# Softmax denominator sums: new split of the key tiles between the Vector engine and GpSimd, with the partial sums merged on GpSimd before the ones-matmul

A Trainium2 kernel in raw Bass, reviewed for correctness before it was run.

## The reference

~~~python
import numpy as np
import jax
import jax.numpy as jnp
def _softmax(x, axis=-1):
    return jax.nn.softmax(x, axis=axis)
def _gelu(x):
    return jax.nn.gelu(x, approximate=True)
def _silu(x):
    return jax.nn.silu(x)
def _sigmoid(x):
    return jax.nn.sigmoid(x)
def _layernorm(x, axis=-1, eps=1e-05):
    m = jnp.mean(x, axis=axis, keepdims=True)
    v = jnp.var(x, axis=axis, keepdims=True)
    return (x - m) / jnp.sqrt(v + eps)
def _scatter_add(tgt, idx, src, axis=0):
    return tgt.at[idx].add(src)
def _segment_sum(src, seg, n):
    return jax.ops.segment_sum(src, seg, n)
kernel_name = 'mk_seq_preln_d1_jaxref_r8_87dfdf'
def setup_inputs(seed: int=0):
    np.random.seed(seed)
    _w = jnp.asarray
    def _L0_attn_setup():
        import jax, jax.numpy as jnp
        import numpy as np
        B, N, D = (4, 256, 128)
        H, HD = (16, 64)
        MAX_SEQ = 512
        INNER = H * HD
        def _rope_tables(n, head_dim):
            inv_freq = 1.0 / 10000.0 ** (jnp.arange(0, head_dim, 2, dtype=jnp.float32) / head_dim)
            pos = jnp.arange(n, dtype=jnp.float32)
            ang = pos[:, None] * inv_freq[None, :]
            return (jnp.sin(ang), jnp.cos(ang))
        key = jax.random.key(seed)
        ks = jax.random.split(key, 5)
        s = 0.02
        return {'x': jax.random.normal(ks[0], (B, N, D), dtype=jnp.float32), 'ln_gamma': jnp.ones((D,), jnp.float32), 'ln_beta': jnp.zeros((D,), jnp.float32), 'w_qkv': jax.random.normal(ks[1], (D, 3 * INNER), dtype=jnp.float32) * s, 'w_out': jax.random.normal(ks[2], (INNER, D), dtype=jnp.float32) * s, 'b_out': jnp.zeros((D,), jnp.float32)}
    _L0_attn_in = _L0_attn_setup()
    def _L0_ffn_setup():
        import jax, jax.numpy as jnp
        import numpy as np
        BLOCK = 16
        _GRID = jnp.array([0.0, 0.5, 1.0, 1.5, 2.0, 3.0, 4.0, 6.0], dtype=jnp.float32)
        _MID = jnp.array([0.25, 0.75, 1.25, 1.75, 2.5, 3.5, 5.0], dtype=jnp.float32)
        def fp4_quant_dequant(x):
            shape = x.shape
            xb = x.reshape(shape[:-1] + (shape[-1] // BLOCK, BLOCK))
            scale = jnp.max(jnp.abs(xb), axis=-1, keepdims=True) / 6.0
            scale = jnp.maximum(scale, jnp.float32(1e-12))
            xn = xb / scale
            idx = jnp.searchsorted(_MID, jnp.abs(xn))
            q = _GRID[idx] * jnp.sign(xn) * scale
            return q.reshape(shape)
        def fp4_linear(x, w):
            xq = fp4_quant_dequant(x)
            wq = fp4_quant_dequant(w)
            return jnp.einsum('bsk,nk->bsn', xq, wq)
        key = jax.random.key(seed)
        k1, k2, k3, k4 = jax.random.split(key, 4)
        H, I = (128, 352)
        x = jax.random.normal(k1, (4, 512, H), dtype=jnp.float32)
        w_gate = jax.random.normal(k2, (I, H), dtype=jnp.float32) * 0.02
        w_up = jax.random.normal(k3, (I, H), dtype=jnp.float32) * 0.02
        w_down = jax.random.normal(k4, (H, I), dtype=jnp.float32) * 0.02
        return {'x': x, 'w_gate': w_gate, 'w_up': w_up, 'w_down': w_down}
    _L0_ffn_in = _L0_ffn_setup()
    _d = {'L0_attn_x': _L0_attn_in['x'], 'L0_attn_ln_gamma': _L0_attn_in['ln_gamma'], 'L0_attn_ln_beta': _L0_attn_in['ln_beta'], 'L0_attn_w_qkv': _L0_attn_in['w_qkv'], 'L0_attn_w_out': _L0_attn_in['w_out'], 'L0_attn_b_out': _L0_attn_in['b_out'], 'L0_ffn_w_gate': _L0_ffn_in['w_gate'], 'L0_ffn_w_up': _L0_ffn_in['w_up'], 'L0_ffn_w_down': _L0_ffn_in['w_down']}
    _x0 = _d['L0_attn_x']
    _d['L0_attn_x'] = jax.random.normal(jax.random.fold_in(jax.random.key(seed), 1), (4, 1024, 128), dtype=_x0.dtype)
    del _x0
    return _d
def reference(L0_attn_x, L0_attn_ln_gamma, L0_attn_ln_beta, L0_attn_w_qkv, L0_attn_w_out, L0_attn_b_out, L0_ffn_w_gate, L0_ffn_w_up, L0_ffn_w_down):
    def _L0_attn_ref(x, ln_gamma, ln_beta, w_qkv, w_out, b_out):
        import jax, jax.numpy as jnp
        import numpy as np
        B, N, D = (4, 256, 128)
        H, HD = (16, 64)
        MAX_SEQ = 512
        INNER = H * HD
        def _rope_tables(n, head_dim):
            inv_freq = 1.0 / 10000.0 ** (jnp.arange(0, head_dim, 2, dtype=jnp.float32) / head_dim)
            pos = jnp.arange(n, dtype=jnp.float32)
            ang = pos[:, None] * inv_freq[None, :]
            return (jnp.sin(ang), jnp.cos(ang))
        b, n, d = x.shape
        mu = jnp.mean(x, axis=-1, keepdims=True)
        var = jnp.var(x, axis=-1, keepdims=True)
        xn = (x - mu) / jnp.sqrt(var + 1e-05) * ln_gamma + ln_beta
        qkv = xn @ w_qkv
        q, k, v = jnp.split(qkv, 3, axis=-1)
        def to_heads(t):
            return t.reshape(b, n, H, HD).transpose(0, 2, 1, 3)
        q, k, v = (to_heads(q), to_heads(k), to_heads(v))
        sin, cos = _rope_tables(n, HD)
        sin = sin[None, None]
        cos = cos[None, None]
        half = HD // 2
        def rotate(t):
            t1, t2 = (t[..., :half], t[..., half:])
            return jnp.concatenate([t1 * cos - t2 * sin, t2 * cos + t1 * sin], axis=-1)
        qr, kr = (rotate(q), rotate(k))
        scale = HD ** (-0.5)
        scores = jnp.einsum('bhid,bhjd->bhij', qr, kr) * scale
        probs = jax.nn.softmax(scores, axis=-1)
        out = jnp.einsum('bhij,bhjd->bhid', probs, v)
        out = out.transpose(0, 2, 1, 3).reshape(b, n, INNER)
        return out @ w_out + b_out
    def _L0_ffn_ref(x, w_gate, w_up, w_down):
        import jax, jax.numpy as jnp
        import numpy as np
        BLOCK = 16
        _GRID = jnp.array([0.0, 0.5, 1.0, 1.5, 2.0, 3.0, 4.0, 6.0], dtype=jnp.float32)
        _MID = jnp.array([0.25, 0.75, 1.25, 1.75, 2.5, 3.5, 5.0], dtype=jnp.float32)
        def fp4_quant_dequant(x):
            shape = x.shape
            xb = x.reshape(shape[:-1] + (shape[-1] // BLOCK, BLOCK))
            scale = jnp.max(jnp.abs(xb), axis=-1, keepdims=True) / 6.0
            scale = jnp.maximum(scale, jnp.float32(1e-12))
            xn = xb / scale
            idx = jnp.searchsorted(_MID, jnp.abs(xn))
            q = _GRID[idx] * jnp.sign(xn) * scale
            return q.reshape(shape)
        def fp4_linear(x, w):
            xq = fp4_quant_dequant(x)
            wq = fp4_quant_dequant(w)
            return jnp.einsum('bsk,nk->bsn', xq, wq)
        gate = fp4_linear(x, w_gate)
        y = fp4_linear(x, w_up)
        h = jax.nn.silu(gate) * y
        return fp4_linear(h, w_down)
    x = L0_attn_x
    x = x + _L0_attn_ref(_layernorm(x, axis=-1), L0_attn_ln_gamma, L0_attn_ln_beta, L0_attn_w_qkv, L0_attn_w_out, L0_attn_b_out)
    x = x + _L0_ffn_ref(_layernorm(x, axis=-1), L0_ffn_w_gate, L0_ffn_w_up, L0_ffn_w_down)
    return x
_drawn_inputs = setup_inputs
def setup_inputs(seed=0):
    import zlib
    import numpy as np
    out = dict(_drawn_inputs(seed))
    spreads = {'L0_attn_ln_gamma': (1.0, 0.6),
     'L0_attn_ln_beta': (0.0, 0.473),
     'L0_attn_b_out': (0.0, 0.1)}
    factors = {'L0_attn_w_qkv': 3.289,
     'L0_attn_w_out': 3.333,
     'L0_ffn_w_gate': 5.669,
     'L0_ffn_w_up': 5.512,
     'L0_ffn_w_down': 5.537}
    for name, (base, spread) in spreads.items():
        noise = np.random.default_rng([zlib.crc32(name.encode()), seed]).standard_normal(out[name].shape)
        drawn = base * np.exp(spread * noise) if base else spread * noise
        out[name] = jnp.asarray(drawn.astype(out[name].dtype))
    for name, factor in factors.items():
        out[name] = (out[name] * factor).astype(out[name].dtype)
    return out
~~~

## The kernel before

This version passed the check below.

Parts that the change does not touch are left out, as marked.

~~~python
import itertools
from contextlib import ExitStack
import numpy as np
import concourse.bass as bass
from concourse import mybir
F32 = mybir.dt.float32
F32R = mybir.dt.float32r
I32 = mybir.dt.int32
ALU = mybir.AluOpType
ACT = mybir.ActivationFunctionType
AX = mybir.AxisListType
PART = 128
BATCH, TOKENS, D = 4, 1024, 128
HEADS, HD = 16, 64
INNER = HEADS * HD
FFN = 352
BLOCK = 16
EPS = 1e-5
SCALE = HD ** -0.5
TILES = BATCH * TOKENS // PART
TPB = TOKENS // PART
PPB = HEADS // 2
PAIRS = BATCH * PPB
JT = TOKENS // PART
CH = 512
RING = 8
STEPS = 2 * JT
HALF = TPB // 2
SETS = 3
COPIED = (0, 4, 6, 8, 12, 14)
FIRST_KEYS = 2
KEY_ORDER = (0, 1, 4, 5, 2, 3, 6, 7)
KEY_AT = (6, 7, 0, 1, 2, 3, 4, 5)
KEY_COLS = TOKENS + 2 * PART
QUARTER = CH // 2
KSL = [(0, 128), (128, 128), (256, FFN - 256)]
GT = 4
GROUPS = TILES // GT
ROUND_C = 1.5 * 2.0 ** 22
TIES_DOWN = 1.0 - 2.0 ** -22
EXPONENT = 0x7F800000
RSQRT_SEED = 0x5F3759DF
def wait(engine, semaphore, value):
    if value > 0:
        engine.wait_ge(semaphore, value)
def each(scale, blocks):
    return scale[:, 0:blocks].unsqueeze(2).broadcast_to([PART, blocks, BLOCK])
def block_program(nc, ctx, x_d, gamma_d, beta_d, wqkv_d, wout_d, bout_d, wg_d, wu_d, wd_d,
                  cos_d, sin_d, ident_d, sums_d, recips_d, out_d):
    def sb(name, shape, dt=F32):
        return ctx.enter_context(nc.sbuf_tensor(name, shape, dt))
    def sem(name):
        return ctx.enter_context(nc.semaphore(name))
# ... lines 54 to 57 left out
    ident = sb("ident", [PART, PART])
    ones = sb("ones", [PART, HD])
    gamma = sb("gamma", [PART, 1])
    beta = sb("beta", [PART, 1])
# ... lines 62 to 107 left out
    W_COLS = 6 * D + FFN
# ... lines 109 to 116 left out
    st = [ctx.enter_context(nc.psum_tensor(f"st{i}", [PART, 2, CH], F32)) for i in range(2)]
    mx = ctx.enter_context(nc.psum_tensor("mx", [PART, 2, CH], F32))
    ms = ctx.enter_context(nc.psum_tensor("ms", [PART, CH], F32))
    po = ctx.enter_context(nc.psum_tensor("po", [PART, CH], F32))
# ... lines 121 to 154 left out
    UNITS = (
# ... lines 156 to 169 left out
    def copies_before(N, u):
        return len(COPIED) * (N - 1) + sum(n < u for n in COPIED) if N > 0 else 0
    def copied(N, u):
        return N > 0 and u in COPIED
    def key_at(tile):
        return bass.ts(KEY_AT[tile], PART)
    FIRST, LAST_P = -2, PAIRS
    def batch_unit(P, d):
        if P % PPB == 5 and P < PAIRS - PPB and d in (3, 4):
            return [("X", P // PPB + 1, d - 3)]
        if P % PPB in (5, 6) and PPB < P < PAIRS and d == 7:
            return [("Y", 2 * (P // PPB - 1) + P % PPB - 5, 0)]
        return []
    def units_at(P, d):
        if P == -2:
            return [("K", 0, d)] if d < 4 else [("V", 0, 0), ("V", 0, 1)] if d == 4 else []
        if P == -1:
            return [[("K", 1, 0)], [("K", 1, 1)], [("K", 1, 2)], [("B", 0, 0)], [("K", 1, 3)], [], [], []][d]
        return [(kind, target(P, kind, u), u) for kind, u in UNITS[d]
                if 0 <= target(P, kind, u) < PAIRS] + batch_unit(P, d)
    def unit_bank(L, u):
        return (ms, po, mx[:, 0], mx[:, 1])[u] if L == 0 else ms
    order = [unit for P in range(FIRST, LAST_P + 1) for d in range(JT) for unit in units_at(P, d)]
    order += [("Y", GROUPS - 2, 0), ("Y", GROUPS - 1, 0)]
    order_of = {unit: n for n, unit in enumerate(order)}
    def filled(engine, unit):
        engine.wait_ge(ms_full, order_of[unit] + 1)
    def read_out(engine, unit):
        engine.wait_ge(ms_free, order_of[unit] + 1)
    def keys_added(P, c):
        return (JT - FIRST_KEYS - 1) * (2 * P + c)
    ATTENTION_ROWS = slice(TPB, TILES)
    def batch_rows(b):
        return slice(b * TPB, (b + 1) * TPB)
    def over_pairs(pair, after={}):
        for P in range(FIRST, LAST_P + 1):
            pair(P)
            if P in after:
                after[P]()
    def over_groups(group, after={}):
        for g in range(GROUPS):
            group(g, g % 2)
            if g in after:
                after[g]()
    def present(P):
        return 0 <= P < PAIRS
    block = ctx.enter_context(nc.Block())
    @block.sync
    def _(sp):
# ... lines 219 to 231 left out
        def load_pair(X):
            w_at = (X % PPB) * PART
            if X >= 2:
                filled(sp, ("V", X - 2, 1))
                filled(sp, ("K", X - 2, 3))
            sp.dma_start(wqkv[:, X % 2, :, :],
# ... lines 238 to 264 left out
        def pair(P):
            F, L = P - 1, P + 2
# ... lines 267 to 292 left out
            sp.dma_start(out_d[g * GT:(g + 1) * GT, :, :].rearrange("t p d -> p t d"),
                         resid[:, g * GT:(g + 1) * GT, :]).then_inc(stored, 16)
        sp.wait_ge(stored, 16 * GROUPS)
    @block.gpsimd
    def _(pool):
        nc.gpsimd.memset(ones[:, :], 1.0)
        nc.gpsimd.memset(maxcol[:, :, :], 0.0)
        nc.gpsimd.memset(one_rows[:, :].bitcast(F32), 0.0)
        nc.gpsimd.memset(w_raw[:, :], 0.0).then_inc(const_done, 1)
        pool.wait_ge(const_done, 1)
        for a in range(2):
            nc.gpsimd.memset(one_rows[HD * a:HD * a + HALF, :].bitcast(F32), 1.0).then_inc(one_rows_done, 1)
        pool.wait_ge(one_rows_done, 2)
        def add_step(P, i):
            c, jt = i // JT, i % JT
            if jt <= FIRST_KEYS:
                return
            wait(pool, exp_done, STEPS * P + i + 1)
            if jt == FIRST_KEYS + 1:
                if P > 0:
                    filled(pool, ("S", P - 1, c))
                first = probs[:, (STEPS * P + i - 1) % RING]
            else:
                pool.wait_ge(key_sum, keys_added(P, c) + jt - FIRST_KEYS - 1)
                first = psum_keys[:, c]
            nc.gpsimd.tensor_tensor(psum_keys[:, c], first, probs[:, (STEPS * P + i) % RING], ALU.add)\
              .then_inc(key_sum, 1)
        chain = [0]
        def link(ins):
            ins.then_inc(pool_step, 1)
            chain[0] += 1
            pool.wait_ge(pool_step, chain[0])
        def round_and_scale(val, exp, scale, blocks):
            b3 = val.rearrange("p (b k) -> p b k", k=BLOCK)
            link(nc.gpsimd.tensor_tensor(val, val, exp, ALU.add))
            link(nc.gpsimd.tensor_tensor(val, val, exp, ALU.subtract))
            return nc.gpsimd.tensor_tensor(b3, b3, each(scale, blocks),
                                           ALU.mult)
        def round_weights():
            pool.wait_ge(w_val_done, 1)
            round_and_scale(w_quant[:, 0:W_COLS], w_work[:, 0:W_COLS], qscale, W_COLS // BLOCK).then_inc(wq_done, 1)
        def y_scales(g):
            pool.wait_ge(y_max_done, g + 1)
            nc.gpsimd.tensor_scalar(y_scale[:, g % 2], y_amax[:, g % 2], 1.0 / 6.0, 1e-12, ALU.mult, ALU.max)\
              .then_inc(y_scale_done, 1)
        def scale_y(g):
            pool.wait_ge(y_recip_done, g + 1)
            link(nc.gpsimd.tensor_scalar(y_recip[:, g % 2], y_recip[:, g % 2], TIES_DOWN, None, ALU.mult))
            y = y_val[g].rearrange("p (b k) -> p b k", k=BLOCK)
            nc.gpsimd.tensor_tensor(y, y, each(y_recip[:, g % 2], CH // BLOCK), ALU.mult).then_inc(y_scaled, 1)
        def round_y(g):
            pool.wait_ge(y_val_done, g + 1)
            round_and_scale(y_val[g], y_exp[:, :], y_scale[:, g % 2], CH // BLOCK).then_inc(yq_done, 1)
        def round_h(g, q):
            pool.wait_ge(h_val_done, g + 1)
            round_and_scale(h_all[g % 4], h_exp[q], h_scale[:, q], GT * FFN // BLOCK).then_inc(hq_done, 1)
        def variance(rows, statistics, root):
            pool.wait_ge(stats_done, statistics)
            mean, var, tmp0, tmp1 = (m[:, rows] for m in (ln_mean, ln_var, ln_tmp0, ln_tmp1))
            me, se, mo, so = (ln_stats[:, rows, i] for i in (1, 2, 4, 5))
            link(nc.gpsimd.tensor_tensor(mean, me, mo, ALU.add))
            link(nc.gpsimd.tensor_scalar(mean, mean, 0.5, None, ALU.mult))
            link(nc.gpsimd.tensor_tensor(tmp0, me, mo, ALU.subtract))
# ... lines 356 to 359 left out
            link(nc.gpsimd.tensor_tensor(var, var, tmp0, ALU.add))
            nc.gpsimd.tensor_scalar(tmp0, var, EPS, None, ALU.add).then_inc(roots_begun, 1)
            pool.wait_ge(roots_begun, root)
        def newton(y, rows, root):
            t, a = ln_tmp0[:, rows], ln_tmp1[:, rows]
            pool.wait_ge(seeds_done, root)
            for _ in range(3):
                link(nc.gpsimd.tensor_tensor(a, y, y, ALU.mult))
# ... lines 368 to 370 left out
        def twice(rows, root):
# ... lines 372 to 374 left out
            link(nc.gpsimd.tensor_tensor(tmp0, tmp1, ln_var[:, rows], ALU.mult))
            nc.gpsimd.tensor_scalar(tmp0, tmp0, EPS, None, ALU.add).then_inc(roots_begun, 1)
            pool.wait_ge(roots_begun, root)
        def shift(rows):
            link(nc.gpsimd.tensor_tensor(ln_shift[:, rows], ln_mean[:, rows], ln_rstd[:, rows], ALU.mult))
# ... lines 380 to 408 left out
        def add_bias(b):
            pool.wait_ge(bout_in, 16)
            pool.wait_ge(xn_done, TPB * (b + 1))
            t = resid[:, b * TPB:(b + 1) * TPB, :]
            nc.gpsimd.tensor_tensor(t, t, bout[:, :].unsqueeze(1).broadcast_to([PART, TPB, D]), ALU.add)\
              .then_inc(bias_added, 1)
        def normalise(F, c):
            pool.wait_ge(recips_in, 32 * (2 * F + c) + 32)
            pool.wait_ge(po_copied, 2 * F + c + 1)
            t = oT[:, F % 2, bass.ts(c, CH)]
            nc.gpsimd.tensor_tensor(t, t, rsum[:, :], ALU.mult).then_inc(norm_done, 1)
        def rope_add(L, s):
            if L == 0:
                return
            pool.wait_ge(cos_done, 4 * L + 2 * s + 2)
            pool.wait_ge(swap_in[s], 64 * L + 64)
            add = nc.gpsimd.tensor_tensor(raw[s], raw[s], swp[s], ALU.add)
            if s == 1:
                add.then_inc(rotated, 1)
            else:
                add.then_inc(keys_rotated, 1)
                pool.wait_ge(keys_rotated, L + 1)
                nc.gpsimd.tensor_tensor(key_rows[:, QUARTER:QUARTER + CH], raw[0][:, CH:TOKENS], raw[0][:, 0:CH],
                                        ALU.subtract)
                nc.gpsimd.tensor_tensor(key_rows[:, 0:QUARTER], raw[0][:, QUARTER:CH], raw[0][:, CH:CH + QUARTER],
                                        ALU.subtract).then_inc(rotated, 1)
        def rope_lo(L, s):
            pool.wait_ge(hi_done, 2 * L + s + 1)
            nc.gpsimd.tensor_tensor(lows[s][:, L % SETS], rotary_out[s][:, 0:TOKENS],
                                    highs[s][:, L % SETS, 0:TOKENS].bitcast(F32), ALU.subtract)\
              .then_inc(lo_done, 1)
        def pair(P):
            F, N, L = P - 1, P + 1, P + 2
            b = (P + 1) // PPB
            for i in range(STEPS):
                if i == (0 if b > 0 else 12) and b < BATCH and P == max(PPB * b - 1, 0):
                    add_bias(b)
                if i == 1 and present(N):
                    rope_lo(N, 1)
                if present(P):
                    attention_norm(P, i)
                    ffn_norm(P, i)
                if i == 2 and present(F):
                    normalise(F, 0)
                if i == 7 and present(L):
                    rope_add(L, 0)
                if i == 9 and present(F):
                    normalise(F, 1)
                if i == 11 and present(L) and L != 1:
                    rope_add(L, 1)
                if i == 12 and present(L):
                    rope_lo(L, 0)
                if i == 13 and L == 1:
                    rope_add(L, 1)
                if present(P):
                    add_step(P, i)
        round_weights()
        over_pairs(pair)
        def group(g, q):
            if g < GROUPS - 1:
# ... lines 469 to 482 left out
    def _(act):
        act.wait_ge(const_done, 1)
        nc.scalar.activation(h_scale[:, 0, 0:1], ones[:, 0:1], ACT.Identity)
        act.wait_ge(ln_in, 48)
        for c in range(2):
# ... lines 488 to 499 left out
        def normalise_x(b, c):
            act.wait_ge(rstd_done, 1)
            if b > 1:
                filled(act, ("X", b - 1, 1))
            else:
                act.wait_ge(xnT_ps, 2)
            for t in range(HALF * c, HALF * c + HALF):
                j = b * TPB + t
                nc.scalar.activation(xn[:, t, :], resid[:, j, :], ACT.Identity, bias=ln_shift[:, j:j + 1],
                                     scale=ln_rstd[:, j:j + 1]).then_inc(xn_done, 1)
        def normalise_y(g):
            b = g // 2
            act.wait_ge(rstd_done, b + 2)
            filled(act, ("V", PPB * b + PPB - 1, 1))
            for t in range(GT):
                j = g * GT + t
                nc.scalar.activation(y_val[g][:, t * D:(t + 1) * D], resid[:, j, :], ACT.Identity,
                                     bias=ln_shift[:, j:j + 1], scale=ln_rstd[:, j:j + 1]).then_inc(y_normalised, 1)
        def x_evac(b, c):
            filled(act, ("X", b, c))
            nc.scalar.activation(xnT[:, b * TOKENS + c * CH:b * TOKENS + (c + 1) * CH], ms[:, :], ACT.Identity,
                                 bias=beta[:, 0:1], scale=gamma[:, 0:1]).then_inc(ms_free, 1)
        def y_evac(g):
            filled(act, ("Y", g, 0))
            nc.scalar.activation(yT[:, g * CH:(g + 1) * CH], ms[:, :], ACT.Copy).then_inc(ms_free, 1)
        def exp(P, i):
            step_n = STEPS * P + i
            act.wait_ge(st_ps, step_n + 1)
            if step_n >= RING:
                act.wait_ge(pv_ps, step_n - RING + 1)
                old, c, jt = (step_n - RING) // STEPS, ((step_n - RING) // JT) % 2, (step_n - RING) % JT
                if jt < FIRST_KEYS:
                    act.wait_ge(key_part, 2 * (2 * old + c) + 2)
                else:
                    act.wait_ge(key_sum, keys_added(old, c) + max(jt - FIRST_KEYS, 1))
            nc.scalar.activation(probs[:, step_n % RING], st[step_n % 2][:, :], ACT.Exp, scale=SCALE)\
              .then_inc(exp_done, 1)
        def v_evac(N, u):
            filled(act, ("V", N, u))
            wait(act, pv_ps, STEPS * (N - 1))
            nc.scalar.activation(v[:, N % 2, HALF * u:HALF * u + HALF].rearrange("p t d -> p (t d)"), ms[:, :], ACT.Copy)\
              .then_inc(ms_free, 1)
        def spread_maxima(N, c, P, d):
            filled(act, ("B", N, c))
            if N > 0 or c > 0:
                act.wait_ge(st_ps, STEPS * (N - 1) + (JT if c == 0 else STEPS) + 2)
            act.wait_ge(mask_done, 1)
            for t in range(HALF):
                last = nc.scalar.activation(max_rows[:, bass.ts(t, PART)], ms[:, 0:PART], ACT.Copy, scale=mask[:, t:t + 1])
                if t == 0:
                    copy_ahead(P, d + 1)
            last.then_inc(ms_free, 1)
        def sum_copy(F, c):
            filled(act, ("S", F, c))
            wait(act, sums_out, 16 * (2 * F + c - 1))
            nc.scalar.activation(sums[:, c, :], ms[:, 0:QUARTER], ACT.Copy).then_inc(ms_free, 1)
        def copy_maxima(N, u):
            wait(act, copy_reduced, copies_before(N, u))
# ... lines 558 to 563 left out
        def po_copy(F, c):
            act.wait_ge(pv_ps, STEPS * F + JT * c + JT)
            if F > 1:
                filled(act, ("O", F - 2, c))
            nc.scalar.activation(oT[:, F % 2, bass.ts(c, CH)], po[:, :], ACT.Copy).then_inc(po_copied, 1)
        def hi(L, s):
            act.wait_ge(rotated, 2 * L + s + 1)
            wait(act, st_ps, STEPS * (L - SETS + 1))
            nc.scalar.activation(highs[s][:, L % SETS], rotary_out[s], ACT.Copy).then_inc(hi_done, 1)
        def pair(P):
            F, L = P - 1, P + 2
            for d in range(JT):
                if d not in (3, 7):
                    copy_ahead(P, d)
                if present(P):
                    exp(P, 2 * d)
                    exp(P, 2 * d + 1)
                if (P, d) in ((-1, 7), (0, 1)):
                    hi(1, P + 1)
                if d == 5 and present(L) and L != 1:
                    hi(L, 0)
                if d == 7 and present(L) and L != 1:
                    hi(L, 1)
                if d == 7 and L == 0:
                    ffn_weights()
                for kind, X, u in units_at(P, d):
                    if kind == "V":
                        v_evac(X, u)
                if (P, d) == (LAST_P, 0):
                    act.wait_ge(pv_ps, STEPS * PAIRS - JT + FIRST_KEYS)
                    act.wait_ge(key_part, 4 * PAIRS)
                    gate_tanh(0, (0,))
                if d == 0 and present(F):
                    po_copy(F, 1)
                if d == 4 and present(P):
                    po_copy(P, 0)
                for kind, X, u in units_at(P, d):
                    if kind == "B":
                        spread_maxima(X, u, P, d)
                    if kind == "S":
                        sum_copy(X, u)
                    if kind == "X":
                        x_evac(X, u)
                    if kind == "Y":
                        y_evac(X)
                if P % PPB == 5 and P < PAIRS - PPB and d in (0, 2):
                    normalise_x(P // PPB + 1, d // 2)
                if P % PPB == 3 and PPB < P < PAIRS and d in (1, 2):
                    normalise_y(2 * (P // PPB - 1) + d - 1)
        def gate_tanh(g, tiles):
            for t in tiles:
                n = GT * g + t
                wait(act, gu_ps, n + 1)
                nc.scalar.activation(tanh_tiles[n % 2], gate_up[n % 2][:, 0, 0:FFN], ACT.Tanh,
                                     scale=0.5).then_inc(tanh_done, 1)
        def copy_hT(g, tiles):
            kn = KSL[2][1]
            for t in tiles:
                wait(act, hT_ps, GT * g + t + 1)
                at = t * 3 * PART
# ... lines 624 to 649 left out
        over_pairs(pair)
        act.wait_ge(key_sum, keys_added(PAIRS, 0))
        act.wait_ge(pv_ps, STEPS * PAIRS)
        gate_tanh(0, (1,))
        over_groups(group)
# ... lines 655 to 658 left out
    def _(dve):
# ... lines 660 to 730 left out
        dve.wait_ge(ln_in, 48)
        nc.vector.tensor_tensor(mask[:, :], ident[:, 0:HALF], ident[:, HD:HD + HALF], ALU.add).then_inc(mask_done, 1)
        dve.wait_ge(mask_done, 1)
        def quantise_weights():
# ... lines 735 to 739 left out
        def row_maxima(N, u):
            banks, t, half = max_unit(N, u)
            dve.wait_ge(mx_full, 16 * N + u + 1)
            out = negmax[:, t // HALF, :, t % HALF, half]
            if not copied(N, u):
                nc.vector.tensor_reduce(out, banks[:, :], AX.X, ALU.max, negate=True).then_inc(mx_free, 1)
                return
            nc.vector.tensor_reduce(out[:, 0:1], banks[:, 0], AX.X, ALU.max, negate=True).then_inc(mx_free, 1)
            dve.wait_ge(max_copied, copies_before(N, u) + 1)
            nc.vector.tensor_reduce(out[:, 1:2], max_copy[:, :], AX.X, ALU.max, negate=True).then_inc(copy_reduced, 1)
        def max_columns(N, c):
            dve.wait_ge(mx_free, 16 * N + (16 if c else 8))
            wait(dve, copy_reduced, copies_before(N, 16 if c else 8))
            nc.vector.tensor_reduce(maxcol[:, c].rearrange("p (a k) -> p a k", a=2)[:, :, 0:HALF], negmax[:, c], AX.X,
                                    ALU.min).then_inc(maxcol_done, 1)
        def first_keys(P, c, a):
            dve.wait_ge(exp_done, STEPS * P + JT * c + FIRST_KEYS)
            if P > 0 and a == 0:
                filled(dve, ("S", P - 1, c))
            nc.vector.tensor_reduce(first_sum[:, c, a], probs[:, 0:FIRST_KEYS, a].rearrange("p r n -> p n r"), AX.X,
                                    ALU.add).then_inc(key_part, 1)
        def rope_parts(L, u):
            s, part = u // 2, bass.ts(u % 2, CH)
            if L == 0 and u == 0:
                dve.wait_ge(tables_in, 32)
            filled(dve, ("K", L, u))
            wait(dve, lo_done, 2 * (L - 1) + s + 1)
            wait(dve, swap_in[s], 64 * L)
            nc.vector.tensor_tensor(raw[s][:, part], unit_bank(L, u)[:, :], cos[:, part], ALU.mult).then_inc(cos_done, 1)
            nc.vector.tensor_tensor(sin_part[:, s, part], unit_bank(L, u)[:, :], sin[:, part], ALU.mult).then_inc(ms_free, 1)
        def first_rotation():
            for s in range(2):
                dve.wait_ge(cos_done, 2 * s + 2)
                dve.wait_ge(swap_in[s], 64)
                add = nc.vector.tensor_tensor(raw[s], raw[s], swp[s], ALU.add)
                if s == 1:
                    add.then_inc(rotated, 1)
                    return
                add.then_inc(keys_rotated, 1)
                dve.wait_ge(keys_rotated, 1)
                nc.vector.tensor_tensor(key_rows[:, QUARTER:QUARTER + CH], raw[0][:, CH:TOKENS], raw[0][:, 0:CH],
                                        ALU.subtract)
                nc.vector.tensor_tensor(key_rows[:, 0:QUARTER], raw[0][:, QUARTER:CH], raw[0][:, CH:CH + QUARTER],
                                        ALU.subtract).then_inc(rotated, 1)
        def reciprocals(F, c):
            dve.wait_ge(sums_in, 16 * (2 * F + c) + 16)
            nc.vector.reciprocal(spread[:, c, :], spread[:, c, :]).then_inc(recip_done, 1)
        def accumulate(F, u):
            filled(dve, ("O", F, u))
            if F > 0:
                read_out(dve, ("O", F - 1, u))
            if F % PPB == 0:
                dve.wait_ge(bias_added, F // PPB + 1)
            first = (F // PPB) * TPB + HALF * u
            t = resid[:, first:first + HALF, :].rearrange("p t d -> p (t d)")
            nc.vector.tensor_tensor(t, ms[:, :], t, ALU.add).then_inc(ms_free, 1)
        def pair(P):
            F = P - 1
            for d in range(JT):
                for second in range(2):
                    N, u = maxima_at(P, d, second)
                    if present(N):
                        row_maxima(N, u)
                        if u in (7, 15):
                            max_columns(N, u // 15)
                for kind, X, u in units_at(P, d):
                    if kind == "K":
                        rope_parts(X, u)
                    if kind == "O" and present(P):
                        accumulate(X, u)
                if (P, d) == (FIRST, 3):
                    first_rotation()
                if present(P) and d in (1, 3, 5, 6):
                    first_keys(P, d // HALF, int(d in (3, 6)))
                if d == 3 and present(F) and present(P):
                    reciprocals(F, 1)
                if d == 7 and present(P):
                    reciprocals(P, 0)
                if present(P):
                    next_batch(P, d)
                    finished_batch(P, d)
        def next_batch(P, d):
            if P < 2 and d in (1, 4, 7):
                n = 2 + 3 * P + d // 3
                dve.wait_ge(x_in[n // 2], 16)
                half_statistics(n // 2, n % 2)
            if P in (2, 3) and d == 4:
                seed_shift((ln_rstd, ln_tmp2)[P - 2], ATTENTION_ROWS, P - 1)
            if P in (2, 3) and d == 7:
# ... lines 829 to 853 left out
        def seed(y, rows):
            y = y[:, rows].bitcast(I32)
            nc.vector.tensor_scalar(y, y, -1.0, float(RSQRT_SEED), ALU.mult, ALU.add).then_inc(seeds_done, 1)
        def maxima_y(g):
            dve.wait_ge(y_normalised, GT * (g + 1))
            if g >= 2:
                dve.wait_ge(y_scale_done, g - 1)
            nc.vector.tensor_reduce(y_amax[:, g % 2], blocked(y_val[g]), AX.X, ALU.max, apply_absolute_value=True)\
              .then_inc(y_max_done, 1)
        def reciprocals_y(g):
            dve.wait_ge(y_scale_done, g + 1)
            if g >= 2:
                dve.wait_ge(y_scaled, g - 1)
            nc.vector.reciprocal(y_recip[:, g % 2], y_scale[:, g % 2]).then_inc(y_recip_done, 1)
        def exponents_y(g):
            dve.wait_ge(y_scaled, g + 1)
            wait(dve, yq_done, g)
            exponents(y_val[g], y_exp[:, :]).then_inc(y_exp_done, 1)
        def constants_y(g):
            dve.wait_ge(y_exp_done, g + 1)
            rounding_constants(y_exp[:, :]).then_inc(y_val_done, 1)
        quantise_weights()
        over_pairs(pair)
        dve.wait_ge(pv_ps, STEPS * PAIRS - JT + FIRST_KEYS)
        dve.wait_ge(key_part, 4 * PAIRS)
        def gated(g, tiles):
            for t in tiles:
                n = GT * g + t
                e, h = tanh_tiles[n % 2], h_all[g % 4][:, t * FFN:(t + 1) * FFN]
                gate, up = (gate_up[t % 2][:, half] for half in range(2))
                if t == 0:
                    wait(dve, hT_ps, GT * (g - 3))
                if n == 1:
                    dve.wait_ge(key_sum, keys_added(PAIRS, 0))
                    dve.wait_ge(pv_ps, STEPS * PAIRS)
                wait(dve, tanh_done, n + 1)
                link(nc.vector.scalar_tensor_tensor(h, e, 1.0, gate[:, 0:FFN], ALU.add, ALU.mult))
                nc.vector.scalar_tensor_tensor(h, h, 0.5, up[:, 0:FFN], ALU.mult, ALU.mult).then_inc(h_done, 1)
        def scales(g, q):
            wait(dve, h_done, GT * g + GT)
# ... lines 894 to 901 left out
        def own_rounding(g, q):
# ... lines 903 to 905 left out
            for half in range(2):
                cols, blocks = slice(half * n, half * n + n), slice(half * n // BLOCK, (half + 1) * n // BLOCK)
                link(nc.vector.scalar_tensor_tensor(last_exp, h_exp[q][:, cols], 1.0, h_round.broadcast_to([PART, n]),
                                                    ALU.max, ALU.mult))
                round_and_scale(h_all[g % 4][:, cols], last_exp, h_amax[:, blocks], n // BLOCK).then_inc(h_own_done, 1)
        def output_half(u):
            accumulate(PAIRS - 1, u)
            read_out(dve, ("O", PAIRS - 1, u))
            half_statistics(BATCH - 1, u)
# ... lines 915 to 963 left out
    def _(pe):
# ... lines 965 to 968 left out
        for c in range(2):
            pe.wait_ge(xn_done, HALF * c + HALF)
            for t in range(HALF):
                last = nc.tensor.transpose(halves[c][:, bass.ts(t, PART)], xn[:, HALF * c + t, :], ident[:, :])
# ... lines 973 to 987 left out
        def scores(P, i):
# ... lines 989 to 993 left out
            if jt == 0:
                read_out(pe, ("B", P, c))
            wait(pe, exp_done, step_n - 1)
            (k_hi, q_hi), (k_lo, q_lo) = ([t[:, P % SETS] for t in part] for part in (highs, lows))
            tile = KEY_ORDER[jt]
# ... lines 999 to 1009 left out
        def times_v(step_n):
            P, i = step_n // STEPS, step_n % STEPS
            c, jt = i // JT, i % JT
            pe.wait_ge(exp_done, step_n + 1)
            if i == 0:
                read_out(pe, ("V", P, 1))
            if jt == 0:
                wait(pe, po_copied, 2 * P + c)
            for a in range(2):
                last = mm(po[HD * a:HD * a + HD, :], v[:, P % 2, KEY_ORDER[jt], HD * a:HD * a + HD],
                          probs[:, step_n % RING, a], start=(jt == 0), stop=(jt == JT - 1))
            last.then_inc(pv_ps, 1)
        def batch(X):
            return xnT[:, (X // PPB) * TOKENS:(X // PPB + 1) * TOKENS]
# ... lines 1024 to 1032 left out
        def project_kq(L, u):
# ... lines 1034 to 1041 left out
            for a in range(2):
                cols = slice(HD * a, HD * a + HD)
                last = mm(unit_bank(L, u)[cols, :], wqkv[:, L % 2, 1 - s, cols], batch(L)[:, bass.ts(c, CH)],
                          start=True, stop=True)
            last.then_inc(ms_full, 1)
        def max_scores(N, u):
            banks, t, half = max_unit(N, u)
            first = QUARTER + CH * (1 - half)
            keys = slice(first, first + CH)
            if N == 0 and u < 7:
# ... lines 1052 to 1057 left out
                    pe.wait_ge(max_copied, copies_before(N, u))
            if u == 0:
                pe.wait_ge(hi_done, 2 * N + 2)
            for a in range(2):
                rows = slice(HD * a, HD * a + HD)
                last = mm(banks[:, a, :], queries_hi[rows, N % SETS, bass.ts(t, PART)],
                          keys_hi[rows, N % SETS, keys], start=(half == 0), stop=True,
                          skip_group_check=(half == 1))
            last.then_inc(mx_full, 1)
        def max_transpose(N, c):
            bank(("B", N, c))
            pe.wait_ge(maxcol_done, 2 * N + c + 1)
            nc.tensor.transpose(ms[:, 0:PART], maxcol[:, c, :], ident[:, :]).then_inc(ms_full, 1)
        def softmax_sums(F, c):
            bank(("S", F, c))
            pe.wait_ge(key_part, 2 * (2 * F + c) + 2)
            pe.wait_ge(key_sum, keys_added(F, c + 1))
            for part in (first_sum, psum_keys):
                for j in range(4):
                    a, quarter = j // 2, bass.ts(j % 2, QUARTER)
                    last = mm(ms[32 * j:32 * j + 32, 0:QUARTER], ones[:, 0:32], part[:, c, a, quarter],
                              start=part is first_sum, stop=part is psum_keys)
            last.then_inc(ms_full, 1)
        def output_projection(F, u):
            bank(("O", F, u))
            pe.wait_ge(norm_done, 2 * F + u + 1)
            pe.wait_ge(wout_in, 16 * (F + 1))
            for t in range(HALF):
                for a in range(2):
                    first = PART * (HALF * u + t) + HD * a
                    last = mm(ms[HD * a:HD * a + HD, bass.ts(t, D)], oT[:, F % 2, first:first + HD], wout[:, :],
                              start=True, stop=True)
            last.then_inc(ms_full, 1)
        def pair(P):
            for d in range(JT):
                N, u = maxima_at(P, d, 0)
                if present(N):
# ... lines 1095 to 1108 left out
                if (P, d) == (LAST_P, 0):
                    pe.wait_ge(mx_free, 16 * PAIRS)
                    gate_and_up(0, (0,))
                for n in (STEPS * P + 2 * d - 2, STEPS * P + 2 * d - 1):
                    if 0 <= n < STEPS * PAIRS:
                        times_v(n)
                for kind, X, u in units_at(P, d):
# ... lines 1116 to 1123 left out
        def transpose_xn(b, c):
            bank(("X", b, c))
            pe.wait_ge(xn_done, TPB * b + HALF * c + HALF)
            for t in range(HALF):
                last = nc.tensor.transpose(ms[:, bass.ts(t, PART)], xn[:, HALF * c + t, :], ident[:, :])
            last.then_inc(ms_full, 1)
        def transpose_y(g):
# ... lines 1131 to 1134 left out
            last.then_inc(ms_full, 1)
        def gate_and_up(g, tiles):
            read_out(pe, ("Y", g, 0))
            for t in tiles:
# ... lines 1139 to 1145 left out
        def transpose_h(g, t):
# ... lines 1147 to 1150 left out
            last.then_inc(hT_ps, 1)
        def down(g, tiles):
            if tiles[0] == 0:
                if g < GROUPS - 1:
# ... lines 1155 to 1190 left out
        over_pairs(pair, {-2: ffn_weights})
        pe.wait_ge(exp_done, STEPS * PAIRS)
        pe.wait_ge(po_copied, 2 * PAIRS)
        gate_and_up(0, (1,))
        over_groups(group)
        for g in (GROUPS - 3, GROUPS - 2, GROUPS - 1):
            down(g, range(GT))
_INS = ['L0_attn_x', 'L0_attn_ln_gamma', 'L0_attn_ln_beta', 'L0_attn_w_qkv', 'L0_attn_w_out',
# ... lines 1199 to 1204 left out
def kernel(**inputs):
# ... lines 1206 to 1211 left out
    for name in _INS:
        a = _np.ascontiguousarray(inputs[name])
        arrays[f"in_{name}_dram"] = a
        args.append(nc.dram_tensor(f"in_{name}_dram", a.shape, _mybir.dt.from_np(a.dtype), kind="ExternalInput").ap())
    cos, sin = rope_tables()
    for name, a in (("cos", cos), ("sin", sin), ("ident", _np.eye(PART, dtype=_np.float32))):
        arrays[f"in_{name}_dram"] = _np.ascontiguousarray(a)
        args.append(nc.dram_tensor(f"in_{name}_dram", a.shape, _mybir.dt.float32, kind="ExternalInput").ap())
    for name in ("sums", "recips"):
        args.append(nc.dram_tensor(name, (2, TOKENS), _mybir.dt.float32, kind="Internal").ap())
    out = nc.dram_tensor("out_0_dram", (TILES, PART, D), _mybir.dt.float32, kind="ExternalOutput").ap()
# ... lines 1223 to 1227 left out
~~~

## The change

The change rebalances the summing of exponentiated key tiles. The Vector engine now reduces tiles 2, 3 and 4 of each half in four quarter-size pieces spread over the schedule, and GpSimd adds tiles 0, 1, 5, 6 and 7. GpSimd then folds the Vector engine's partial sum into `psum_keys`, so `softmax_sums` needs one group of four matmuls instead of two accumulating groups. The key and ring waits are re-derived for the new split through `keys_added` and `key_part`.

~~~diff
--- before.py
+++ after.py
@@ -27,9 +27,9 @@
 STEPS = 2 * JT
 HALF = TPB // 2
 SETS = 3
 COPIED = (0, 4, 6, 8, 12, 14)
-FIRST_KEYS = 2
+VECTOR_TILES = (2, 3, 4)
 KEY_ORDER = (0, 1, 4, 5, 2, 3, 6, 7)
 KEY_AT = (6, 7, 0, 1, 2, 3, 4, 5)
 KEY_COLS = TOKENS + 2 * PART
 QUARTER = CH // 2
@@ -196,9 +196,9 @@
         engine.wait_ge(ms_full, order_of[unit] + 1)
     def read_out(engine, unit):
         engine.wait_ge(ms_free, order_of[unit] + 1)
     def keys_added(P, c):
-        return (JT - FIRST_KEYS - 1) * (2 * P + c)
+        return (JT - len(VECTOR_TILES)) * (2 * P + c)
     ATTENTION_ROWS = slice(TPB, TILES)
     def batch_rows(b):
         return slice(b * TPB, (b + 1) * TPB)
     def over_pairs(pair, after={}):
@@ -304,20 +304,24 @@
             nc.gpsimd.memset(one_rows[HD * a:HD * a + HALF, :].bitcast(F32), 1.0).then_inc(one_rows_done, 1)
         pool.wait_ge(one_rows_done, 2)
         def add_step(P, i):
             c, jt = i // JT, i % JT
-            if jt <= FIRST_KEYS:
+            if jt == 0 or jt in VECTOR_TILES:
                 return
             wait(pool, exp_done, STEPS * P + i + 1)
-            if jt == FIRST_KEYS + 1:
+            if jt == 1:
                 if P > 0:
                     filled(pool, ("S", P - 1, c))
                 first = probs[:, (STEPS * P + i - 1) % RING]
             else:
-                pool.wait_ge(key_sum, keys_added(P, c) + jt - FIRST_KEYS - 1)
+                pool.wait_ge(key_sum, keys_added(P, c) + jt - len(VECTOR_TILES) - 1)
                 first = psum_keys[:, c]
             nc.gpsimd.tensor_tensor(psum_keys[:, c], first, probs[:, (STEPS * P + i) % RING], ALU.add)\
               .then_inc(key_sum, 1)
+        def add_vector_sum(P, c):
+            pool.wait_ge(key_part, 4 * (2 * P + c) + 4)
+            pool.wait_ge(key_sum, keys_added(P, c) + JT - len(VECTOR_TILES) - 1)
+            nc.gpsimd.tensor_tensor(psum_keys[:, c], psum_keys[:, c], first_sum[:, c], ALU.add).then_inc(key_sum, 1)
         chain = [0]
         def link(ins):
             ins.then_inc(pool_step, 1)
             chain[0] += 1
@@ -448,9 +452,13 @@
                 if present(P):
                     attention_norm(P, i)
                     ffn_norm(P, i)
                 if i == 2 and present(F):
+                    add_vector_sum(F, 1)
+                if i == 2 and present(F):
                     normalise(F, 0)
+                if i == 9 and present(P):
+                    add_vector_sum(P, 0)
                 if i == 7 and present(L):
                     rope_add(L, 0)
                 if i == 9 and present(F):
                     normalise(F, 1)
@@ -527,12 +535,12 @@
             act.wait_ge(st_ps, step_n + 1)
             if step_n >= RING:
                 act.wait_ge(pv_ps, step_n - RING + 1)
                 old, c, jt = (step_n - RING) // STEPS, ((step_n - RING) // JT) % 2, (step_n - RING) % JT
-                if jt < FIRST_KEYS:
-                    act.wait_ge(key_part, 2 * (2 * old + c) + 2)
+                if jt in VECTOR_TILES:
+                    act.wait_ge(key_part, 4 * (2 * old + c) + 4)
                 else:
-                    act.wait_ge(key_sum, keys_added(old, c) + max(jt - FIRST_KEYS, 1))
+                    act.wait_ge(key_sum, keys_added(old, c) + max(jt - len(VECTOR_TILES), 1))
             nc.scalar.activation(probs[:, step_n % RING], st[step_n % 2][:, :], ACT.Exp, scale=SCALE)\
               .then_inc(exp_done, 1)
         def v_evac(N, u):
             filled(act, ("V", N, u))
@@ -589,10 +597,10 @@
                 for kind, X, u in units_at(P, d):
                     if kind == "V":
                         v_evac(X, u)
                 if (P, d) == (LAST_P, 0):
-                    act.wait_ge(pv_ps, STEPS * PAIRS - JT + FIRST_KEYS)
-                    act.wait_ge(key_part, 4 * PAIRS)
+                    act.wait_ge(pv_ps, STEPS * PAIRS - JT + VECTOR_TILES[0])
+                    act.wait_ge(key_sum, keys_added(PAIRS - 1, 1) + 1)
                     gate_tanh(0, (0,))
                 if d == 0 and present(F):
                     po_copy(F, 1)
                 if d == 4 and present(P):
@@ -751,14 +759,16 @@
             dve.wait_ge(mx_free, 16 * N + (16 if c else 8))
             wait(dve, copy_reduced, copies_before(N, 16 if c else 8))
             nc.vector.tensor_reduce(maxcol[:, c].rearrange("p (a k) -> p a k", a=2)[:, :, 0:HALF], negmax[:, c], AX.X,
                                     ALU.min).then_inc(maxcol_done, 1)
-        def first_keys(P, c, a):
-            dve.wait_ge(exp_done, STEPS * P + JT * c + FIRST_KEYS)
-            if P > 0 and a == 0:
-                filled(dve, ("S", P - 1, c))
-            nc.vector.tensor_reduce(first_sum[:, c, a], probs[:, 0:FIRST_KEYS, a].rearrange("p r n -> p n r"), AX.X,
-                                    ALU.add).then_inc(key_part, 1)
+        def vector_sum(P, c, q):
+            dve.wait_ge(exp_done, STEPS * P + JT * c + VECTOR_TILES[-1] + 1)
+            if P > 0 and q == 0:
+                dve.wait_ge(key_sum, keys_added(P - 1, c + 1))
+            a, part = q // 2, bass.ts(q % 2, QUARTER)
+            tiles = probs[:, VECTOR_TILES[0]:VECTOR_TILES[-1] + 1, a, part]
+            nc.vector.tensor_reduce(first_sum[:, c, a, part], tiles.rearrange("p r n -> p n r"), AX.X, ALU.add)\
+              .then_inc(key_part, 1)
         def rope_parts(L, u):
             s, part = u // 2, bass.ts(u % 2, CH)
             if L == 0 and u == 0:
                 dve.wait_ge(tables_in, 32)
@@ -808,10 +818,13 @@
                     if kind == "O" and present(P):
                         accumulate(X, u)
                 if (P, d) == (FIRST, 3):
                     first_rotation()
-                if present(P) and d in (1, 3, 5, 6):
-                    first_keys(P, d // HALF, int(d in (3, 6)))
+                if d == 0 and present(F):
+                    vector_sum(F, 1, 3)
+                if present(P):
+                    for c, q in {2: [(0, 0)], 3: [(0, 1)], 4: [(0, 2), (0, 3)], 6: [(1, 0)], 7: [(1, 1), (1, 2)]}.get(d, []):
+                        vector_sum(P, c, q)
                 if d == 3 and present(F) and present(P):
                     reciprocals(F, 1)
                 if d == 7 and present(P):
                     reciprocals(P, 0)
@@ -873,10 +886,10 @@
             dve.wait_ge(y_exp_done, g + 1)
             rounding_constants(y_exp[:, :]).then_inc(y_val_done, 1)
         quantise_weights()
         over_pairs(pair)
-        dve.wait_ge(pv_ps, STEPS * PAIRS - JT + FIRST_KEYS)
-        dve.wait_ge(key_part, 4 * PAIRS)
+        dve.wait_ge(pv_ps, STEPS * PAIRS - JT + VECTOR_TILES[0])
+        dve.wait_ge(key_sum, keys_added(PAIRS - 1, 1) + 1)
         def gated(g, tiles):
             for t in tiles:
                 n = GT * g + t
                 e, h = tanh_tiles[n % 2], h_all[g % 4][:, t * FFN:(t + 1) * FFN]
@@ -1069,15 +1082,13 @@
             pe.wait_ge(maxcol_done, 2 * N + c + 1)
             nc.tensor.transpose(ms[:, 0:PART], maxcol[:, c, :], ident[:, :]).then_inc(ms_full, 1)
         def softmax_sums(F, c):
             bank(("S", F, c))
-            pe.wait_ge(key_part, 2 * (2 * F + c) + 2)
             pe.wait_ge(key_sum, keys_added(F, c + 1))
-            for part in (first_sum, psum_keys):
-                for j in range(4):
-                    a, quarter = j // 2, bass.ts(j % 2, QUARTER)
-                    last = mm(ms[32 * j:32 * j + 32, 0:QUARTER], ones[:, 0:32], part[:, c, a, quarter],
-                              start=part is first_sum, stop=part is psum_keys)
+            for j in range(4):
+                a, quarter = j // 2, bass.ts(j % 2, QUARTER)
+                last = mm(ms[32 * j:32 * j + 32, 0:QUARTER], ones[:, 0:32], psum_keys[:, c, a, quarter],
+                          start=True, stop=True)
             last.then_inc(ms_full, 1)
         def output_projection(F, u):
             bank(("O", F, u))
             pe.wait_ge(norm_done, 2 * F + u + 1)
~~~

## The check

The check is the build for the chip, then a run in the instruction-level simulator with its race detector on. The run must end, and the outputs must be finite and agree with the reference within bounds. The ways it can end:

A. it passes
B. a data race: two accesses to the same memory (SBUF, PSUM or DRAM) that nothing orders, a PSUM bank conflict among them
C. a semaphore race: a wait that different increments can meet, or an increment or clear that is not ordered with a wait and can change what the wait sees
D. deadlock or hang: instructions wait on each other for ever, whether the build finds the cycle, the simulator stops, or the run times out
E. NaN or inf turns up in an output or on the way
F. wrong values: finite, but they differ from the reference by more than the check allows
G. a read of memory that was never written or still holds another tile's data, or an access out of bounds
H. the build refuses the kernel: no space, an operand or instruction that the hardware rules do not allow, or a check of the builder such as low-precision accumulation
I. the chip stops the program with an error

## The review, before the run

**Adds per half.** GpSimd adds at jt = 1, 5, 6, 7 and once in `add_vector_sum`. That is five, equal to `JT - len(VECTOR_TILES)`, so totals agree with `keys_added`. The order of the increments needs a separate check.

**`key_sum` trip by trip.**
- Pair 0, c=0: `add_step` at i=1,5,6,7 gives 1 to 4. `add_vector_sum(0, 0)` at i=9 gives 5, ahead of `add_step(0, 9)`.
- Pair 0, c=1: i=9,13,14,15 gives 6 to 9.
- Pair 1: `add_step(1, 1)` runs at i=1 and gives 10. `add_vector_sum(0, 1)` sits under `if i == 2 and present(F)` and gives 11.

The c=1 fold is therefore increment 10F+11, while 10F+10 belongs to the next pair's first add. The pattern holds for F = 0 to 30. Only F = 31 lines up, because pair 32 has no `add_step`, and the total ends at 320.

**`psum_keys[:, 1]`, GpSimd writes and PE reads. This deserves the least trust.** `softmax_sums(F, 1)` keeps only `pe.wait_ge(key_sum, keys_added(F, c + 1))`, which is 10F+10. For F = 0 it opens at 10, when `add_step(1, 1)` completes. GpSimd then rewrites `psum_keys[:, 1]` in `add_vector_sum(0, 1)` while the matmuls may be reading it. The old `key_part` wait is gone from PE, and it would not have covered this write anyway.

**Other paths that could order the two.**
- `exp(P, 8)` waits for `keys_added(P, 0) + 1` = 10P+1, which is after the fold. It reaches PE through `exp_done` only around d=4.
- `exp(P, 0)` to `exp(P, 7)` wait for at most 10F+9, or for `key_part`.
- The UNITS table is not shown. `reciprocals(F, 1)` runs at d=3 and needs the S result after its trip through DRAM. Symmetry with `reciprocals(P, 0)` at d=7 puts S(F, 1) near d=1, before that ordering arrives.
- `norm_done` from `normalise(F, 0)` follows the fold in GpSimd's queue. It helps only if O(F, 0) precedes S(F, 1) on PE, which is unlikely.

The Trainium skill's architecture page says engines run in parallel and synchronise only through semaphores, so nothing found here holds PE back. If PE wins, tiles 2 to 4 are missing from the denominators.

**Checked and found safe.**
- GpSimd's own chain: `add_step(P, 5)` waits 10P+1 and the fold waits keys_added+4, so each covers the preceding write to its half.
- Ring reuse on GpSimd slots: slots 0 and 1 wait +1, and slots 5, 6, 7 wait +2, +3, +4. With the shifted order, 10P+2 is still `add_step(P, 5)`. The c=1 values 10P+6 to 10P+9 match too.
- Ring reuse on slots 2 to 4: four `key_part` increments per half. (F, 1, 3) is issued at d=0 before (P, 0, 0), so 8P+4 and 8P+8 are right.
- `first_sum[:, 0]` reuse: the wait for `keys_added(P - 1, 1)` is exactly the c=0 fold.
- `first_sum[:, 1]` reuse: the direct wait is one short, but `exp_done` ≥ 16P+13 implies `exp(P, 8)`, which waited for 10P+1.
- `softmax_sums(P, 0)` waits 10P+5, exactly the c=0 fold.
- Tail: 316 covers `add_step(31, 9)`, the last GpSimd read of slots 0 and 1. The later wait for 320 covers everything.
- Shapes: the reduce input is [128, 256, 3] into [128, 256]. The fold is [128, 2, 512] on all operands.
- PSUM: four single matmuls, each on its own 32-partition quadrant, start and stop both true. The sum is only reassociated, so numerics are harmless.
- Deadlock: S(P, 0) now needs the Vector engine through d=4. It would hang if S came before d=4. Its partner's d=7 suggests d=5.

Chances: A 7%, B 81%, C 2%, D 5%, E 0.5%, F 3%, G 0.5%, H 1%, I 0%.
Forecast: B

## The result

The version failed with a data race.

~~~text
RaceCondition: Single-core race (core 0)
READ(psum_keys) without proper synchronization with prior op WRITE(psum_keys) which is Pool instruction #40, but this READ is only synchronized with Pool instructions through #39.
Prior Instruction I-1280 :  PL TensorTensor wait:S[key_sum]>=9 out=[dt.float32@psum_keys_set+1024:[[2048, 128], [1, 1024]]] in=[dt.float32@psum_keys_set+1024:[[2048, 128], [1, 1024]], dt.float32@first_sum_set+1024:[[2048, 128], [1, 1024]]] op=AluOpType.add  update:S[key_sum]++1
Current Instruction I-11434 :  PE Matmult wait:S[key_sum]>=10 out=[dt.float32@ms_set:[[512, 32], [1, 256]]] in=[dt.float32@psum_keys_set+1024:[[2048, 128], [1, 256]], dt.float32@ones_set:[[64, 128], [1, 32]]] start_tensor_calc=True stop_tensor_calc=True tile_size=(128, 32) tile_position=(0, 0) 
~~~

## The repair

A later version passed the same check. Against the failing version:

~~~diff
--- before.py
+++ after.py
@@ -130,19 +130,19 @@
     bias_added = sem("bias_added")
     xn_done, xnT_ps, xnT_done = sem("xn_done"), sem("xnT_ps"), sem("xnT_done")
     wq_done, wT_ps, wT_done = sem("wq_done"), sem("wT_ps"), sem("wT_done")
     pair_in, wout_in = [sem("even_pair_in"), sem("odd_pair_in")], sem("wout_in")
     mx_full, mx_free, ms_full, ms_free = (sem(n) for n in ("mx_full", "mx_free", "ms_full", "ms_free"))
     po_copied = sem("po_copied")
     cos_done, swap_in = sem("cos_done"), [sem("swap_k_in"), sem("swap_q_in")]
     keys_rotated = sem("keys_rotated")
     rotated, hi_done, lo_done = sem("rotated"), sem("hi_done"), sem("lo_done")
-    mask_done, key_part = sem("mask_done"), sem("key_part")
+    mask_done, key_part, whole_sum = sem("mask_done"), sem("key_part"), sem("whole_sum")
     maxcol_done = sem("maxcol_done")
     max_copied, copy_reduced = sem("max_copied"), sem("copy_reduced")
     st_ps, exp_done, pv_ps, key_sum = sem("st_ps"), sem("exp_done"), sem("pv_ps"), sem("key_sum")
     recip_done, norm_done = sem("recip_done"), sem("norm_done")
     sums_out, sums_in, recips_out, recips_in = (sem(n) for n in ("sums_out", "sums_in", "recips_out", "recips_in"))
     stats_done, roots_begun, seeds_done, rstd_done = (sem(n) for n in ("stats_done", "roots_begun", "seeds_done",
                                                                        "rstd_done"))
     y_normalised, y_max_done, y_scale_done = sem("y_normalised"), sem("y_max_done"), sem("y_scale_done")
     y_recip_done, y_scaled, y_exp_done = sem("y_recip_done"), sem("y_scaled"), sem("y_exp_done")
@@ -191,19 +191,19 @@
         return (ms, po, mx[:, 0], mx[:, 1])[u] if L == 0 else ms
     order = [unit for P in range(FIRST, LAST_P + 1) for d in range(JT) for unit in units_at(P, d)]
     order += [("Y", GROUPS - 2, 0), ("Y", GROUPS - 1, 0)]
     order_of = {unit: n for n, unit in enumerate(order)}
     def filled(engine, unit):
         engine.wait_ge(ms_full, order_of[unit] + 1)
     def read_out(engine, unit):
         engine.wait_ge(ms_free, order_of[unit] + 1)
     def keys_added(P, c):
-        return (JT - len(VECTOR_TILES)) * (2 * P + c)
+        return (JT - len(VECTOR_TILES) - 1) * (2 * P + c)
     ATTENTION_ROWS = slice(TPB, TILES)
     def batch_rows(b):
         return slice(b * TPB, (b + 1) * TPB)
     def over_pairs(pair, after={}):
         for P in range(FIRST, LAST_P + 1):
             pair(P)
             if P in after:
                 after[P]()
     def over_groups(group, after={}):
@@ -313,20 +313,20 @@
                     filled(pool, ("S", P - 1, c))
                 first = probs[:, (STEPS * P + i - 1) % RING]
             else:
                 pool.wait_ge(key_sum, keys_added(P, c) + jt - len(VECTOR_TILES) - 1)
                 first = psum_keys[:, c]
             nc.gpsimd.tensor_tensor(psum_keys[:, c], first, probs[:, (STEPS * P + i) % RING], ALU.add)\
               .then_inc(key_sum, 1)
         def add_vector_sum(P, c):
             pool.wait_ge(key_part, 4 * (2 * P + c) + 4)
-            pool.wait_ge(key_sum, keys_added(P, c) + JT - len(VECTOR_TILES) - 1)
-            nc.gpsimd.tensor_tensor(psum_keys[:, c], psum_keys[:, c], first_sum[:, c], ALU.add).then_inc(key_sum, 1)
+            pool.wait_ge(key_sum, keys_added(P, c + 1))
+            nc.gpsimd.tensor_tensor(psum_keys[:, c], psum_keys[:, c], first_sum[:, c], ALU.add).then_inc(whole_sum, 1)
         chain = [0]
         def link(ins):
             ins.then_inc(pool_step, 1)
             chain[0] += 1
             pool.wait_ge(pool_step, chain[0])
         def round_and_scale(val, exp, scale, blocks):
             b3 = val.rearrange("p (b k) -> p b k", k=BLOCK)
             link(nc.gpsimd.tensor_tensor(val, val, exp, ALU.add))
             link(nc.gpsimd.tensor_tensor(val, val, exp, ALU.subtract))
@@ -757,19 +757,19 @@
             nc.vector.tensor_reduce(out[:, 1:2], max_copy[:, :], AX.X, ALU.max, negate=True).then_inc(copy_reduced, 1)
         def max_columns(N, c):
             dve.wait_ge(mx_free, 16 * N + (16 if c else 8))
             wait(dve, copy_reduced, copies_before(N, 16 if c else 8))
             nc.vector.tensor_reduce(maxcol[:, c].rearrange("p (a k) -> p a k", a=2)[:, :, 0:HALF], negmax[:, c], AX.X,
                                     ALU.min).then_inc(maxcol_done, 1)
         def vector_sum(P, c, q):
             dve.wait_ge(exp_done, STEPS * P + JT * c + VECTOR_TILES[-1] + 1)
             if P > 0 and q == 0:
-                dve.wait_ge(key_sum, keys_added(P - 1, c + 1))
+                dve.wait_ge(whole_sum, 2 * P + c - 1)
             a, part = q // 2, bass.ts(q % 2, QUARTER)
             tiles = probs[:, VECTOR_TILES[0]:VECTOR_TILES[-1] + 1, a, part]
             nc.vector.tensor_reduce(first_sum[:, c, a, part], tiles.rearrange("p r n -> p n r"), AX.X, ALU.add)\
               .then_inc(key_part, 1)
         def rope_parts(L, u):
             s, part = u // 2, bass.ts(u % 2, CH)
             if L == 0 and u == 0:
                 dve.wait_ge(tables_in, 32)
             filled(dve, ("K", L, u))
@@ -1077,19 +1077,19 @@
                           keys_hi[rows, N % SETS, keys], start=(half == 0), stop=True,
                           skip_group_check=(half == 1))
             last.then_inc(mx_full, 1)
         def max_transpose(N, c):
             bank(("B", N, c))
             pe.wait_ge(maxcol_done, 2 * N + c + 1)
             nc.tensor.transpose(ms[:, 0:PART], maxcol[:, c, :], ident[:, :]).then_inc(ms_full, 1)
         def softmax_sums(F, c):
             bank(("S", F, c))
-            pe.wait_ge(key_sum, keys_added(F, c + 1))
+            pe.wait_ge(whole_sum, 2 * F + c + 1)
             for j in range(4):
                 a, quarter = j // 2, bass.ts(j % 2, QUARTER)
                 last = mm(ms[32 * j:32 * j + 32, 0:QUARTER], ones[:, 0:32], psum_keys[:, c, a, quarter],
                           start=True, stop=True)
             last.then_inc(ms_full, 1)
         def output_projection(F, u):
             bank(("O", F, u))
             pe.wait_ge(norm_done, 2 * F + u + 1)
             pe.wait_ge(wout_in, 16 * (F + 1))
~~~

## Which parts matter

Each of these was run through the same check:

- only the part of the repair at lines 139 to 139 (from `mask_done, key_part = sem("mask_done"), sem("key_part")`) of the failing version: failed with a data race, as before
- only the part of the repair at lines 200 to 200 (from `return (JT - len(VECTOR_TILES)) * (2 * P + c)`) of the failing version: failed with a data race, as before
- the repair without its part at lines 200 to 200 (from `return (JT - len(VECTOR_TILES)) * (2 * P + c)`) of the failing version: deadlocked ("DeadlockException: Deadlock detected! / simulate(): machine quiescent with 46 timeline(s) still parked — deadlock: /   core 0 I-109: parked on SemWait { wait: SyncWait { sync_type: semaphore, id: 124, ant_name: Some("ms_free"), wait_mode: sem_ge_imm, wait_value: Some(19), wait_reg: None }, receive_overhead_ns: 0 }")
- the repair without its part at lines 322 to 323 (from `pool.wait_ge(key_sum, keys_added(P, c) + JT - len(VECTOR_TILES) - 1)`) of the failing version: deadlocked ("DeadlockException: Deadlock detected! / simulate(): machine quiescent with 44 timeline(s) still parked — deadlock: /   core 0 I-109: parked on SemWait { wait: SyncWait { sync_type: semaphore, id: 124, ant_name: Some("ms_free"), wait_mode: sem_ge_imm, wait_value: Some(19), wait_reg: None }, receive_overhead_ns: 0 }")
- the repair without its part at lines 766 to 766 (from `dve.wait_ge(key_sum, keys_added(P - 1, c + 1))`) of the failing version: passed the check
- the repair without its part at lines 1086 to 1086 (from `pe.wait_ge(key_sum, keys_added(F, c + 1))`) of the failing version: failed with a data race, as before

## Why

**The fault.** `softmax_sums` takes its permission to read `psum_keys[:, c]` from a count that another instruction can complete. It waits with `pe.wait_ge(key_sum, keys_added(F, c + 1))`. That count includes both the `add_step` adds and the `add_vector_sum` folds, for both halves. The wait is right for every half only if each half's five increments, its fold among them, come before the next half's first increment. GpSimd's program does not issue them in that order.

**Count for pair 0.**
- `add_step` at i = 1, 5, 6, 7 brings `key_sum` to 4.
- At i = 9, `add_vector_sum(0, 0)` brings it to 5, then `add_step(0, 9)` to 6.
- i = 13, 14, 15 bring it to 9.
- In `pair(1)`, `add_step(1, 1)` brings it to 10. It writes `psum_keys[:, 0]`, the other half.
- Only then does `if i == 2 and present(F):` reach `add_vector_sum(F, 1)`, which makes 11.

`softmax_sums(0, 1)` waits for `keys_added(0, 2)` = 10, so it opens one increment before the fold of its own half.

**The message fits.** The Pool instruction waits `S[key_sum]>=9`, which is `keys_added(0, 1) + 4`. It updates `psum_keys_set+1024`, the c = 1 half, from `first_sum_set+1024`. The PE instruction waits `S[key_sum]>=10` and reads the same half. PE is covered through Pool #39 and needs #40. Part of GpSimd's program is left out, so #39 cannot be counted out from the print.

In general the wait is 10F+10 and the fold is 10F+11, for F = 0 to 30. For F = 31 there is no later `add_step`, so the fold itself is number 320 and the wait is correct.

**What repairs it.** The fold gets its own semaphore, `whole_sum`. Folds run in the order (0,0), (0,1), (1,0), and so on, so fold (F, c) is number 2F+c+1. `softmax_sums` now waits for exactly that number. This cures the fault, because the read is tied to the write it needs and not only to some later or earlier count.

The runs of parts show how the pieces depend on each other:
- Without the wait at line 1086 the data race remains. `key_sum` alone no longer counts any fold.
- Without lines 322 to 323 the fold still increments `key_sum`, and nothing increments `whole_sum`. `softmax_sums(0, 0)` on PE waits for a 1 that no instruction gives. The run deadlocked.
- Without line 200, `keys_added` still counts five per half while `key_sum` gets four. `add_vector_sum(0, 0)` waits for 5 at i = 9 with the count at 4. The fifth increment would come from `add_step(0, 9)`, which stands behind it in GpSimd's own queue. The run deadlocked.
- The semaphore alone (line 139) and the new count alone (line 200) each left a data race.
- Without the new `vector_sum` wait at line 766 the check passed, so that line is not needed for it. A likely reason is that the Vector engine passes `reciprocals` for the earlier pair's same half first. Its `sums_in` wait follows `softmax_sums`, and so the fold. The SP lines in that chain are left out.

**Not settled.** Neither deadlock print names the engine of I-109, which is parked on `ms_free`. The messages of the partial runs that raced are not printed. The place of S(F, 1) within a pair is in a left-out table. No run shows whether PE would in fact have read before the fold finished.

## On a chip

Yes, it could do harm: the Trainium skill's architecture page says the engines run in parallel and synchronise only through semaphores, and the printed wait lets PE read before the fold. An early read would leave some or all of key tiles 2 to 4 out of the c = 1 denominators, making the softmax weights too large. Whether PE wins that race on silicon is not shown.

## The review in hindsight

The review was right on the letter, the buffer, the pair of accesses and the values. The deciding step was to list the increments in GpSimd's program order instead of comparing totals: "The c=1 fold is therefore increment 10F+11, while 10F+10 belongs to the next pair's first add." The tool's `>=9` and `>=10` are the numbers this gives for F = 0.

It then checked the other paths that could have ordered PE behind the fold. It dismissed the `exp` waits by value and place: `exp(P, 0)` to `exp(P, 7)` wait for at most 10F+9, and `exp(P, 8)` was judged to reach PE too late. The `norm_done` path it called unlikely, without a proof from the print. Where the left-out UNITS table mattered, it said so and argued from `reciprocals`.

It also saw that the Vector engine's `first_sum[:, 1]` wait is one short but covered by `exp_done`, so it did not count that as a second fault. No real flaw shows.

## What to carry to other kernels

When work is moved so that one counting semaphore serves several kinds of instruction, number the increments in the order in which the issuing engine runs them. Matching totals do not show that a given wait is met by the write it needs. Look hardest where a step is deferred into the next loop trip, because the next trip's first increment can take its place. A separate semaphore for the final write keeps other kinds of instruction out of its count, though its own increments must be numbered in the same way. The increment and the old semaphore's counts must be changed together with it: two partial repairs here deadlocked.
